# A change to a kernel

A Trainium2 kernel in raw Bass. Each change is traced through the code before it is run; then its result is given, and at the end why.

## The inputs

From the reference program:

~~~python
kernel_name = 'mk_adj_ffn_d1_adj_r2_9a0968'
~~~

The reference program's inputs, by name, type and shape:

~~~text
x: float32 [512, 128]
adj: int32 [512, 512]
L0_gnn_h_neigh: float32 [512, 128]
L0_gnn_Wq: float32 [128, 128]
L0_gnn_bq: float32 [128]
L0_gnn_Wk: float32 [128, 128]
L0_gnn_bk: float32 [128]
L0_gnn_Wv: float32 [128, 128]
L0_gnn_bv: float32 [128]
L0_gnn_Wo: float32 [128, 128]
L0_gnn_bo: float32 [128]
L0_gnn_E: float32 [2, 128]
L0_ffn_w1s: float32 [255, 128]
L0_ffn_b1s: float32 [255]
L0_ffn_w2s: float32 [255, 128, 128]
L0_ffn_b2s: float32 [255, 128]
~~~

## The kernel

This version passes the check below.

~~~python
from contextlib import ExitStack
import concourse.bass as bass
from concourse import mybir
F32 = mybir.dt.float32
I32 = mybir.dt.int32
F16 = mybir.dt.float16
BF16 = mybir.dt.bfloat16
AX_X = mybir.AxisListType.X
ALU = mybir.AluOpType
ACT = mybir.ActivationFunctionType
P = 128
N_TOK = 512
N_NEIGH = 512
D = 128
HEADS = 8
DH = D // HEADS
TILES = N_TOK // P
NT = N_NEIGH // P
UNITS = TILES * HEADS
DEPTH = 7
LEVELS = DEPTH + 1
NODES = 2 ** LEVELS - 1
NODES_PAD = 2 ** LEVELS
LEAVES = 2 ** DEPTH
LEAF0 = LEAVES - 1
EPS = 1e-5
MASKED = 1e9
SCALE = float(DH) ** -0.5
RING = 4
W2_PARTS = 4
HALF = 4
STEP = 2 * HALF
BY_DVE = (2, 3)
BY_ACT = STEP - sum(BY_DVE)
SUMS = STEP
SUMMED_AFTER = ((), (0, 1), (2,), (3,))
STORED_AFTER = ((), (), (0, 1), (2, 3))
LAG = 2
PARTS = 3
PAIRS = ((0, 0), (0, 1), (0, 2), (1, 0), (1, 1), (2, 0))
STACK = len(PAIRS) * DH
K_RUNS = ((0, 3, 0), (3, 2, 0), (5, 1, 0))
Q_SLICES = ((0, P), (P, N_TOK))
GROUPS = ((0, 2), (2, 4))
TILE_SLICES = tuple((lo // P, hi // P) for lo, hi in Q_SLICES)
Q_RUNS = tuple((r, 1, pair[0]) for r, pair in enumerate(PAIRS))
BIASES = 2 * D + NODES
BV, BO, B1 = 0, D, 2 * D
def list_entries(nc, engine, nodes, at):
    at = nc.s_assert_within(at, 0, TILES * NODES_PAD - STEP,
                            skip_runtime_bounds_check_because="at is a multiple of STEP inside the lists")
    _, found = nc.values_load_multi_w_load_instructions(
        nodes[0:1, bass.ds(at, STEP)], engines=(engine,), min_val=0, max_val=NODES,
        skip_runtime_bounds_check_because="entries are node numbers, NODES past the list's end")
    return found
def list_lengths(nc, engine, entries):
    _, lengths = nc.values_load_multi_w_load_instructions(
        entries[0:1, 0:TILES], engines=(engine,), min_val=STEP, max_val=NODES_PAD)
    return lengths
def tile_turns(nc, eng, lengths, nodes, turn, after):
    start = STEP
    for s in range(TILES):
        end = eng.snap(lengths[s] + start)
        with eng.Fori(start, end, STEP) as e:
            turn(s, list_entries(nc, eng.engine, nodes, e - start + s * NODES_PAD), e)
        after(s, end)
        start = end
def gnn_ffn_kernel(nc, x, adj, neigh_t, w_t, cols, rows, w1_t, w2_t, b2, k_parts, q_parts, x1_rows, out):
    with ExitStack() as ctx:
        def sb(name, shape, dt=F32):
            return ctx.enter_context(nc.sbuf_tensor(name, shape, dt))
        def ps(name):
            return ctx.enter_context(nc.psum_tensor(name, [P, 512], F32))
        def sem(name):
            return ctx.enter_context(nc.semaphore(name))
        def view(tensor, lo, size, dt, pattern, **dims):
            return tensor.rearrange("p a n -> p (a n)").bitcast(dt)[:, lo:lo + size].rearrange(pattern, **dims)
        w2 = sb("w2", [P, NODES_PAD, D])
        x_sb = sb("x_sb", [P, TILES, D])
        mask = sb("mask", [P, TILES, N_NEIGH], BF16)
        msg = sb("msg", [P, N_NEIGH])
        w_sb = sb("w_sb", [P, 4, D])
        col_sb = sb("col_sb", [P, 4])
        row_sb = sb("row_sb", [P, BIASES])
        w1_sb = sb("w1_sb", [P, NODES])
        b2_sb = sb("b2_sb", [P, 2, D])
        ident = sb("ident", [P, P])
        ones_h = sb("ones_h", [P, P], F16)
        before = sb("before", [P, P], F16)
        count_row = sb("count_row", [P, N_TOK], F16)
        tile_row = sb("tile_row", [P, TILES + 1])
        node_col = sb("node_col", [P, 2], F16)
        token_col = sb("token_col", [P, TILES], F16)
        mhalf = sb("mhalf", [P, TILES])
        stats = sb("stats", [P, TILES, 6])
        mv = sb("mv", [P, TILES, 2])
        veps = sb("veps", [P, TILES])
        rstd = sb("rstd", [P, TILES])
        row_pair = sb("row_pair", [P, 2, TILES * D])
        h_sb, o_sb = (row_pair[:, i, :].rearrange("p (t d) -> p t d", d=D) for i in range(2))
        h_t = sb("h_t", [P, N_TOK])
        early = sb("early", [P, 2 * HEADS + PARTS, N_NEIGH], BF16)
        k_st = early[:, 0:HEADS, :]
        q_st = early[:, HEADS:2 * HEADS, :]
        k_p = early[:, 2 * HEADS:, :]
        q_p = sb("q_p", [P, PARTS, N_TOK], BF16)
        v_st = sb("v_st", [P, NT, HEADS, PARTS, DH], BF16)
        prob = sb("prob", [P, RING, N_NEIGH])
        prob_t = sb("prob_t", [P, 2, 2, N_NEIGH], F16)
        negmax = sb("negmax", [P, TILES, HEADS])
        psums = sb("psums", [P, TILES, HEADS])
        live = sb("live", [P, TILES, HEADS])
        o_t = sb("o_t", [P, N_TOK])
        x1 = sb("x1", [P, TILES, D])
        sides = sb("sides", [P, TILES, LEAVES, 2], F16)
        path = sb("path", [P, TILES, NODES_PAD], F16)
        path_s = sb("path_s", [P, TILES, NODES_PAD], F16)
        picked = sb("picked", [P, TILES, LEVELS])
        picked_p = sb("picked_p", [P, TILES, PARTS, LEVELS], BF16)
        weight_s = sb("weight_s", [P, TILES, LEVELS])
        leaf_count = sb("leaf_count", [P, P], F16)
        pos = sb("pos", [P, TILES])
        from_tile = sb("from_tile", [P, TILES, TILES + 1], F16)
        coef = sb("coef", [P, TILES, NODES_PAD])
        turned_up = sb("turned_up", [1, TILES], I32)
        scaled_sb = sb("scaled_sb", [P, BY_ACT, D])
        active_h = sb("active_h", [P, 2, TILES], F16)
        active = sb("active", [P, 2 * TILES])
        rank = sb("rank", [P, 2 * TILES])
        counts_sb = sb("counts_sb", [P, 2, TILES + 1])
        entries = sb("entries", [1, TILES], I32)
        token_s = sb("token_s", [P, TILES], I32)
        adj_sb = prob[:].bitcast(I32)
        k_f, q_f, v_f = o_t[:], x1[:].rearrange("p t d -> p (t d)"), o_sb[:].rearrange("p t d -> p (t d)")
        perm = view(prob[:], 0, TILES * N_TOK, F16, "p (t s) -> p t s", s=N_TOK)
        chosen = view(prob[:], TILES * N_TOK, 2 * TILES * NODES_PAD, F16, "p (c k) -> p c k", c=2)
        nodes = view(row_pair[0:1], 0, TILES * NODES_PAD, I32, "p (a n) -> p (a n)", a=1)
        scores_b = view(mask[:], 0, TILES * NODES_PAD, F32, "p (t n) -> p t n", n=NODES_PAD)
        prod = prob_t[:].rearrange("p a b n -> p (a b n)").bitcast(F32).rearrange("p (t n) -> p t n", n=NODES_PAD)
        coef_t = prod.rearrange("p t n -> p (t n)").rearrange("p (c n) -> p c n", c=2)
        h_p = view(q_p[:], 0, TILES * 2 * D, F16, "p (t i d) -> p t i d", i=2, d=D)
        place_l = o_t[:].rearrange("p (t n) -> p t n", n=LEAVES)
        hs_t = msg
        acc = view(early[:], 0, (SUMS + 1) * TILES * D, F32, "p (j t d) -> p j t d", t=TILES, d=D)
        result = x1
        s_ps = ctx.enter_context(nc.psum_tensor("s_ps", [P, 4, 512], F32))
        score_ps = [s_ps[:, i, :] for i in range(2)]
        o_ps = [s_ps[:, 2 + i, 0:HEADS * PARTS * DH] for i in range(2)]
        turn_ps = [ps(f"turn_ps{i}") for i in range(2)]
        aux_ps = ps("aux_ps")
        misc_ps = ps("misc_ps")
        product_ps = [[s_ps[:, j, 0:D] for j in range(HALF)],
                      [b[:, 0:D] for b in (turn_ps[0], turn_ps[1], aux_ps, misc_ps)]]
        x_in, adj_in, w_in, neigh_in = sem("x_in"), sem("adj_in"), sem("w_in"), sem("neigh_in")
        col_in, row_in, b2_zero, b2_in, w1_in = (
            sem("col_in"), sem("row_in"), sem("b2_zero"), sem("b2_in"), sem("w1_in"))
        w2_in = [sem(f"w2_in{i}") for i in range(W2_PARTS)]
        consts, consts2, msg_ready, mask_ready = sem("consts"), sem("consts2"), sem("msg_ready"), sem("mask_ready")
        veps_ready, rstd_ready, h_ready, ht_ready = (
            sem("veps_ready"), sem("rstd_ready"), sem("h_ready"), sem("ht_ready"))
        x_biased, k_split, v_split = sem("x_biased"), sem("k_split"), sem("v_split")
        q_split, q_done, q_stacked = ([sem(f"{what}{i}") for i in range(len(Q_SLICES))]
                                      for what in ("q_split", "q_done", "q_stacked"))
        k_done, h_turned, v_done = sem("k_done"), sem("h_turned"), sem("v_done")
        k_out, q_out, k_stacked = sem("k_out"), sem("q_out"), sem("k_stacked")
        scored, masked, exped, turned, hi_moved, lo_moved, summed = (
            sem("scored"), sem("masked"), sem("exped"), sem("turned"), sem("hi_moved"), sem("lo_moved"),
            sem("summed"))
        o_moved = sem("o_moved")
        vstep = sem("vstep")
        live_ready, o_ready, o_turned, ot_ready, projected, x1_ready = (
            sem("live_ready"), sem("o_ready"), sem("o_turned"), sem("ot_ready"), sem("projected"), sem("x1_ready"))
        h_split, x1_out, node_scored, path_ready, leaves_counted, leaf_count_ready = (
            sem("h_split"), sem("x1_out"), sem("node_scored"), sem("path_ready"), sem("leaves_counted"),
            sem("leaf_count_ready"))
        placed, perm_ready, path_sorted, path_s_ready, h_sorted, hs_ready = (
            sem("placed"), sem("perm_ready"), sem("path_sorted"), sem("path_s_ready"), sem("h_sorted"),
            sem("hs_ready"))
        pos_ready, counts_moved, tokens_moved = sem("pos_ready"), sem("counts_moved"), sem("tokens_moved")
        tokens_sorted, counted, active_ready, ranked, chosen_ready, listed, lists_ready = (
            sem("tokens_sorted"), sem("counted"), sem("active_ready"), sem("ranked"), sem("chosen_ready"),
            sem("listed"), sem("lists_ready"))
        picked_ready, weighted, picked_split, weight_sorted, coef_ready, coef_turned, coef_t_ready = (
            sem("picked_ready"), sem("weighted"), sem("picked_split"), sem("weight_sorted"), sem("coef_ready"),
            sem("coef_turned"), sem("coef_t_ready"))
        x1_sorted, biased, bias_moved, acc_zero = (
            sem("x1_sorted"), sem("biased"), sem("bias_moved"), sem("acc_zero"))
        multiplied, multiplied_last, added, scaled, pooled = (
            [sem(f"{what}{half}") for half in range(2)]
            for what in ("multiplied", "multiplied_last", "added", "scaled", "pooled"))
        tile_done, stored = sem("tile_done"), sem("stored")
        block = ctx.enter_context(nc.Block())
        def stack(eng, dst, src, runs, stacked, lo=0, hi=512):
            parts = src.rearrange("i (c h) n -> (i c) h n", h=HEADS)
            for r, n, i in runs:
                eng.dma_start(dst[r * DH:(r + n) * DH, :, lo:hi], parts[i * DH:(i + n) * DH, :, lo:hi]).then_inc(stacked, 16)
        def by_act(half):
            first = (HALF - BY_DVE[0]) * half
            return [(first + j - BY_DVE[half], j) for j in range(BY_DVE[half], HALF)]
        @block.sync
        def _(sp):
            sp.dma_start(msg[:], neigh_t).then_inc(neigh_in, 16)
            sp.dma_start(x_sb[:], x.rearrange("(t p) d -> p t d", p=P)).then_inc(x_in, 16)
            sp.dma_start(adj_sb, adj.rearrange("(t p) n -> p t n", p=P)).then_inc(adj_in, 16)
            sp.wait_ge(k_split, 2 * PARTS)
            sp.dma_start(k_parts.rearrange("i p n -> p i n"), k_p[:]).then_inc(k_out, 16)
            for i, (lo, hi) in enumerate(Q_SLICES):
                sp.wait_ge(q_split[i], 2 * PARTS)
                sp.dma_start(q_parts.rearrange("i p n -> p i n")[:, :, lo:hi], q_p[:, :, lo:hi]).then_inc(q_out, 16)
                if i == 0:
                    sp.wait_ge(k_out, 16)
                    stack(sp, k_st, k_parts, K_RUNS, k_stacked)
                sp.wait_ge(q_out, 16 * (i + 1))
                stack(sp, q_st, q_parts, Q_RUNS, q_stacked[i], lo, hi)
            sp.wait_ge(k_stacked, 16 * len(K_RUNS))
            sp.wait_ge(b2_zero, 1)
            sp.dma_start(b2_sb[:, 0, :], b2[0:P, :]).then_inc(b2_in, 16)
            sp.dma_start(b2_sb[0:NODES - P, 1, :], b2[P:NODES, :]).then_inc(b2_in, 16)
            per = NODES_PAD // W2_PARTS
            for i in range(W2_PARTS):
                n0, n1 = i * per, min((i + 1) * per, NODES)
                sp.dma_start(w2[:, n0:n1, :], w2_t[:, n0 * D:n1 * D].rearrange("p (n o) -> p n o", o=D)
                             ).then_inc(w2_in[i], 16)
        @block.gpsimd
        def _(pool):
            nc.gpsimd.memset(ident[:], 0.0).then_inc(consts, 1)
            nc.gpsimd.memset(mhalf[:], -0.5).then_inc(consts, 1)
            pool.wait_ge(consts, 1)
            nc.gpsimd.affine_select(out=ident[:], in_=ident[:], compare_op=ALU.not_equal, fill=1.0,
                                    base=0, pattern=[[-1, P]], channel_multiplier=1).then_inc(consts, 1)
            nc.gpsimd.memset(b2_sb[:], 0.0).then_inc(b2_zero, 1)
            pool.wait_ge(consts, 3)
            for i, (t0, t1) in enumerate(TILE_SLICES):
                pool.wait_ge(veps_ready, i + 1)
                nc.gpsimd.tensor_tensor(rstd[:, t0:t1], veps[:, t0:t1], mhalf[:, t0:t1], ALU.pow
                                        ).then_inc(rstd_ready, 1)
            pool.wait_ge(row_in, 16)
            pool.wait_ge(h_ready, 2)
            nc.gpsimd.tensor_tensor(x_sb[:], x_sb[:], row_sb[:, BO:BO + D].unsqueeze(1).to_broadcast([P, TILES, D]),
                                    ALU.add).then_inc(x_biased, 1)
            for i in range(PARTS - 1):
                pool.wait_ge(v_split, 2 * i + 2)
                nc.gpsimd.tensor_tensor(v_f.rearrange("p (a c) -> p a c", c=DH),
                                        v_f.rearrange("p (a c) -> p a c", c=DH),
                                        v_st[:, :, :, i, :].rearrange("p m h c -> p (m h) c"),
                                        ALU.subtract).then_inc(v_split, 1)
            nc.gpsimd.memset(ones_h[:], 1.0).then_inc(consts2, 1)
            nc.gpsimd.memset(w2[:, NODES:NODES_PAD, :], 0.0).then_inc(consts2, 1)
            nc.gpsimd.memset(path[:], 0.0).then_inc(consts2, 1)
            nc.gpsimd.memset(before[:], 1.0).then_inc(consts2, 1)
            pool.wait_ge(consts2, 4)
            nc.gpsimd.memset(path[:, :, 0:1], 1.0).then_inc(consts2, 1)
            nc.gpsimd.affine_select(out=before[:], in_=before[:], compare_op=ALU.is_gt, fill=0.0,
                                    base=0, pattern=[[1, P]], channel_multiplier=-1).then_inc(consts2, 1)
            nc.gpsimd.iota(count_row[:], [[1, N_TOK]], base=0, channel_multiplier=0,
                           allow_small_or_imprecise_dtypes=True).then_inc(consts2, 1)
            nc.gpsimd.iota(tile_row[:], [[P, TILES + 1]], base=0, channel_multiplier=0,
                           allow_small_or_imprecise_dtypes=True).then_inc(consts2, 1)
            nc.gpsimd.iota(node_col[:], [[P, 2]], base=-NODES, channel_multiplier=1,
                           allow_small_or_imprecise_dtypes=True).then_inc(consts2, 1)
            nc.gpsimd.iota(token_col[:], [[P, TILES]], base=0, channel_multiplier=1,
                           allow_small_or_imprecise_dtypes=True).then_inc(consts2, 1)
            for i, (t0, t1) in enumerate(GROUPS):
                pool.wait_ge(veps_ready, 3 + i)
                nc.gpsimd.tensor_tensor(rstd[:, t0:t1], veps[:, t0:t1], mhalf[:, t0:t1], ALU.pow
                                        ).then_inc(rstd_ready, 1)
            pool.wait_ge(summed, UNITS)
            pool.wait_ge(lo_moved, UNITS)
            for i in range(len(Q_SLICES)):
                pool.wait_ge(q_stacked[i], 16 * len(Q_RUNS))
            pool.wait_ge(k_out, 16)
            nc.gpsimd.memset(acc[:, 1:SUMS], 0.0).then_inc(acc_zero, 1)
            for half in range(2):
                pool.sem_inc(pooled[half], STEP)
            pool.wait_ge(x1_out, 16)
            pool.wait_ge(tokens_moved, 1)
            for t in range(TILES):
                nc.gpsimd.indirect_dma_start(out=acc[:, 0, t, :], out_offset=None, in_=x1_rows,
                                             in_offset=bass.IndirectOffsetOnAxis(ap=token_s[:, t:t + 1], axis=0)
                                             ).then_inc(x1_sorted, 16)
            pool.wait_ge(lists_ready, 2)
            pool.wait_ge(acc_zero, 1)
            def pool_up(s, found, e):
                for half in range(2):
                    pool.wait_ge(scaled[half], e + STEP)
                    pool.wait_ge(pooled[half], e)
                    for i, j in by_act(half):
                        mine = acc[:, half * HALF + j, s, :]
                        ins = nc.gpsimd.tensor_tensor(mine, mine, scaled_sb[:, i, :], ALU.add)
                    ins.then_inc(pooled[half], STEP)
            def store(s, end):
                for tile in STORED_AFTER[s]:
                    pool.wait_ge(tile_done, tile + 1)
                    nc.gpsimd.indirect_dma_start(out=out, out_offset=bass.IndirectOffsetOnAxis(
                        ap=token_s[:, tile:tile + 1], axis=0), in_=result[:, tile, :], in_offset=None
                                                 ).then_inc(stored, 16)
            tile_turns(nc, pool, list_lengths(nc, pool.engine, entries), nodes, pool_up, store)
            pool.wait_ge(stored, 16 * TILES)
        @block.scalar
        def _(act):
            act.dma_start(col_sb[:], cols).then_inc(col_in, 16)
            act.dma_start(w_sb[:], w_t.rearrange("p (m o) -> p m o", m=4)).then_inc(w_in, 16)
            act.preload_act_table(ACT.Exp)
            act.dma_start(row_sb[:], rows.to_broadcast([P, BIASES])).then_inc(row_in, 16)
            act.dma_start(w1_sb[:], w1_t).then_inc(w1_in, 16)
            act.wait_ge(k_done, 1)
            nc.scalar.activation(k_f, aux_ps[:], ACT.Identity, bias=col_sb[:, 1:2]).then_inc(k_split, 1)
            for i in range(PARTS):
                act.wait_ge(k_split, 2 * i + 1)
                nc.scalar.activation(k_p[:, i, :], k_f, ACT.Copy).then_inc(k_split, 1)
            for i in range(PARTS):
                act.wait_ge(v_split, 2 * i + 1)
                nc.scalar.activation(v_st[:, :, :, i, :].rearrange("p m h c -> p (m h) c"),
                                     v_f.rearrange("p (a c) -> p a c", c=DH), ACT.Copy).then_inc(v_split, 1)
            for u in range(UNITS + LAG):
                if u >= LAG:
                    v = u - LAG
                    act.wait_ge(turned, v + 1)
                    if v >= 2:
                        act.wait_ge(summed, v - 1)
                    nc.scalar.activation(prob_t[:, v % 2, 0, :], turn_ps[v % 2][:], ACT.Copy).then_inc(hi_moved, 1)
                if u < UNITS:
                    t, h = divmod(u, HEADS)
                    act.wait_ge(masked, u + 1)
                    nc.scalar.activation(prob[:, u % RING, :], prob[:, u % RING, :], ACT.Exp,
                                         bias=negmax[:, t, h:h + 1], scale=-1.0,
                                         accum_out=psums[:, t, h:h + 1]).then_inc(exped, 1)
            act.preload_act_table(ACT.Gelu)
            for i, (t0, t1) in enumerate(GROUPS):
                act.wait_ge(o_turned, i + 1)
                nc.scalar.activation(o_t[:, t0 * P:t1 * P], turn_ps[i][:, t0 * P:t1 * P], ACT.Copy
                                     ).then_inc(ot_ready, 1)
            act.wait_ge(x1_ready, len(GROUPS))
            act.dma_start(x1_rows.rearrange("(t p) d -> p t d", p=P), x1[:]).then_inc(x1_out, 16)
            for i, (t0, t1) in enumerate(GROUPS):
                act.wait_ge(h_turned, 3 + i)
                nc.scalar.activation(h_t[:, t0 * P:t1 * P], turn_ps[i][:, t0 * P:t1 * P], ACT.Copy
                                     ).then_inc(ht_ready, 1)
            act.wait_ge(picked_ready, 1)
            nc.scalar.activation(picked[:], picked[:], ACT.Abs).then_inc(weighted, 1)
            act.wait_ge(weighted, 1)
            nc.scalar.activation(picked[:], picked[:], ACT.Gelu).then_inc(weighted, 1)
            act.wait_ge(path_sorted, 1)
            nc.scalar.activation(path_s[:], s_ps[:, 2:4, :].rearrange("p b (s n) -> p (b s) n", n=NODES_PAD),
                                 ACT.Copy).then_inc(path_s_ready, 1)
            act.wait_ge(listed, 1)
            nc.scalar.activation(nodes[:], s_ps[0:1, 0:2, :].rearrange("p a n -> p (a n)"), ACT.Copy,
                                 bias=float(NODES)).then_inc(lists_ready, 1)
            act.wait_ge(h_sorted, 1)
            nc.scalar.activation(hs_t[:], turn_ps[1][:], ACT.Copy).then_inc(hs_ready, 1)
            act.wait_ge(lists_ready, 2)
            lengths = list_lengths(nc, act.engine, entries)
            for c in range(2):
                act.wait_ge(coef_turned, c + 1)
                nc.scalar.activation(coef_t[:, c, :], (turn_ps[1], misc_ps)[c][:], ACT.Copy
                                     ).then_inc(coef_t_ready, 1)
            for half in range(2):
                act.sem_inc(scaled[half], STEP)
            def scale(s, found, e):
                for half in range(2):
                    act.wait_ge(multiplied_last[half], e)
                    act.wait_ge(pooled[half], e)
                    for i, j in by_act(half):
                        ins = nc.scalar.activation(scaled_sb[:, i, :], product_ps[half][j], ACT.Copy,
                                                   scale=coef[:, s, bass.ds(found[HALF * half + j], 1)])
                    ins.then_inc(scaled[half], STEP)
            def move_biases(s, end):
                if s < len(GROUPS):
                    t0, t1 = GROUPS[s]
                    act.wait_ge(biased, s + 1)
                    nc.scalar.activation(acc[:, SUMS, t0:t1], misc_ps[:, t0 * D:t1 * D].rearrange(
                        "p (t d) -> p t d", d=D), ACT.Copy).then_inc(bias_moved, 1)
            tile_turns(nc, act, lengths, nodes, scale, move_biases)
        @block.tensor
        def _(pe):
            def transposes(bank, src, done, t0=0, t1=TILES):
                for t in range(t0, t1):
                    last = nc.tensor.transpose(bank[:, t * P:(t + 1) * P], src[:, t, :], ident[:])
                last.then_inc(done, 1)
            pe.wait_ge(consts, 3)
            pe.wait_ge(w_in, 16)
            pe.wait_ge(msg_ready, 1)
            nc.tensor.matmul(aux_ps[:], w_sb[:, 1, :], msg[:], start=True, stop=True).then_inc(k_done, 1)
            for i, ((lo, hi), (t0, t1)) in enumerate(zip(Q_SLICES, TILE_SLICES)):
                pe.wait_ge(h_ready, i + 1)
                transposes(turn_ps[i], h_sb, h_turned, t0, t1)
                if i == 1:
                    for m in range(NT):
                        last = nc.tensor.matmul(turn_ps[0][:, m * D:(m + 1) * D], msg[:, m * P:(m + 1) * P],
                                                w_sb[:, 2, :], start=True, stop=True)
                    last.then_inc(v_done, 1)
                    pe.wait_ge(k_split, 1)
                pe.wait_ge(ht_ready, i + 1)
                nc.tensor.matmul((misc_ps, aux_ps)[i][:, 0:hi - lo], w_sb[:, 0, :], h_t[:, lo:hi],
                                 start=True, stop=True).then_inc(q_done[i], 1)
            def scores(u):
                t, h = divmod(u, HEADS)
                if u >= 2:
                    pe.wait_ge(masked, u - 1)
                if u == HEADS:
                    pe.wait_ge(q_stacked[1], 16 * len(Q_RUNS))
                nc.tensor.matmul(score_ps[u % 2], q_st[0:STACK, h, t * P:(t + 1) * P], k_st[0:STACK, h, :],
                                 start=True, stop=True).then_inc(scored, 1)
            def weighted_values(u):
                t, h = divmod(u, HEADS)
                pe.wait_ge(lo_moved, u + 1)
                if h == 0 and t >= 2:
                    pe.wait_ge(o_moved, t - 1)
                for i in range(2):
                    for m in range(NT):
                        last = nc.tensor.matmul(o_ps[t % 2][:, h * PARTS * DH:(h + 1) * PARTS * DH],
                                                prob_t[:, u % 2, i, m * P:(m + 1) * P],
                                                v_st[:, m, h].rearrange("p i c -> p (i c)"),
                                                start=(i == 0 and m == 0), stop=(i == 1 and m == NT - 1))
                last.then_inc(summed, 1)
            pe.wait_ge(k_stacked, 16 * len(K_RUNS))
            pe.wait_ge(q_stacked[0], 16 * len(Q_RUNS))
            scores(0)
            scores(1)
            for u in range(UNITS):
                if u + 2 < UNITS:
                    scores(u + 2)
                pe.wait_ge(exped, u + 1)
                if u >= 2:
                    pe.wait_ge(lo_moved, u - 1)
                if u == 0:
                    pe.wait_ge(v_split, 1)
                if u == 1:
                    pe.wait_ge(ht_ready, 2)
                for m in range(NT):
                    last = nc.tensor.transpose(turn_ps[u % 2][:, m * P:(m + 1) * P],
                                               prob[:, u % RING, m * P:(m + 1) * P], ident[:])
                last.then_inc(turned, 1)
                if u == LAG:
                    pe.wait_ge(v_split, 2 * PARTS)
                if u >= LAG:
                    weighted_values(u - LAG)
            for u in range(UNITS - LAG, UNITS):
                weighted_values(u)
            for i, (t0, t1) in enumerate(GROUPS):
                pe.wait_ge(o_ready, i + 1)
                transposes(turn_ps[i], o_sb, o_turned, t0, t1)
            for i, (t0, t1) in enumerate(GROUPS):
                pe.wait_ge(ot_ready, i + 1)
                for t in range(t0, t1):
                    last = nc.tensor.matmul((misc_ps, aux_ps)[i][:, t * D:(t + 1) * D], o_t[:, t * P:(t + 1) * P],
                                            w_sb[:, 3, :], start=True, stop=True)
                last.then_inc(projected, 1)
            for i, (t0, t1) in enumerate(GROUPS):
                pe.wait_ge(h_ready, 3 + i)
                transposes(turn_ps[i], h_sb, h_turned, t0, t1)
            pe.wait_ge(w1_in, 16)
            for i, (t0, t1) in enumerate(GROUPS):
                pe.wait_ge(ht_ready, 3 + i)
                for t in range(t0, t1):
                    last = nc.tensor.matmul(s_ps[:, i, (t - t0) * NODES_PAD:(t - t0) * NODES_PAD + NODES],
                                            h_t[:, t * P:(t + 1) * P], w1_sb[:], start=True, stop=True)
                last.then_inc(node_scored, 1)
            pe.wait_ge(consts2, 10)
            pe.wait_ge(path_ready, 1)
            for t in range(TILES):
                last = nc.tensor.matmul(aux_ps[:, 0:1], path[:, t, LEAF0:NODES], ones_h[:, 0:1],
                                        start=(t == 0), stop=(t == TILES - 1))
            last.then_inc(leaves_counted, 1)
            pe.wait_ge(leaf_count_ready, 1)
            for t in range(TILES):
                dst = turn_ps[0][:, t * LEAVES:(t + 1) * LEAVES]
                nc.tensor.matmul(dst, leaf_count[:], before[:], start=True, stop=False)
                for other in range(t):
                    nc.tensor.matmul(dst, ones_h[:], path[:, other, LEAF0:NODES], start=False, stop=False)
                last = nc.tensor.matmul(dst, before[:], path[:, t, LEAF0:NODES], start=False, stop=True)
            last.then_inc(placed, 1)
            def by_order(dst, s, values, stop=True):
                n = len(values(0))
                for t in range(TILES):
                    for i, value in enumerate(values(t)):
                        last = nc.tensor.matmul(dst, perm[:, t, s * P:(s + 1) * P], value,
                                                start=(t == 0 and i == 0), stop=(t == TILES - 1 and i == n - 1))
                return last
            pe.wait_ge(pos_ready, 1)
            for c in range(2):
                for t in range(TILES):
                    last = nc.tensor.matmul(aux_ps[:, c * (TILES + 1):(c + 1) * (TILES + 1)],
                                            path[:, t, c * P:(c + 1) * P], from_tile[:, t, :],
                                            start=(t == 0), stop=(t == TILES - 1))
            last.then_inc(counted, 1)
            pe.wait_ge(active_ready, 1)
            nc.tensor.matmul(misc_ps[:, 0:TILES], before[:], active_h[:, 0, :], start=True, stop=True)
            nc.tensor.matmul(misc_ps[:, TILES:2 * TILES], ones_h[:], active_h[:, 0, :], start=True, stop=False)
            nc.tensor.matmul(misc_ps[:, TILES:2 * TILES], before[:], active_h[:, 1, :], start=False, stop=True)
            for c in range(2):
                last = nc.tensor.matmul(misc_ps[0:1, 2 * TILES:3 * TILES], ones_h[:, 0:1], active_h[:, c, :],
                                        start=(c == 0), stop=(c == 1))
            last.then_inc(ranked, 1)
            pe.wait_ge(perm_ready, 1)
            for s in range(TILES):
                last = by_order(turn_ps[0][:, s:s + 1], s, lambda t: [token_col[:, t:t + 1]])
            last.then_inc(tokens_sorted, 1)
            for s in range(TILES):
                last = by_order(s_ps[:, 2 + s // 2, (s % 2) * NODES_PAD:(s % 2 + 1) * NODES_PAD], s,
                                lambda t: [path[:, t, :]])
            last.then_inc(path_sorted, 1)
            pe.wait_ge(chosen_ready, 1)
            for half in range(2):
                for c in range(2):
                    last = nc.tensor.matmul(s_ps[0:1, half, :], node_col[:, c:c + 1],
                                            chosen[:, c, half * 512:(half + 1) * 512],
                                            start=(c == 0), stop=(c == 1))
            last.then_inc(listed, 1)
            pe.wait_ge(picked_split, 2 * PARTS - 1)
            pe.wait_ge(counts_moved, 1)
            for s in range(TILES):
                last = by_order(aux_ps[:, s * PARTS * LEVELS:(s + 1) * PARTS * LEVELS], s,
                                lambda t: [picked_p[:, t].rearrange("p i l -> p (i l)")])
            last.then_inc(weight_sorted, 1)
            pe.wait_ge(h_split, 2)
            for t in range(TILES):
                for i in range(2):
                    last = nc.tensor.matmul(turn_ps[1][:], h_p[:, t, i, :], perm[:, t, :],
                                            start=(t == 0 and i == 0), stop=(t == TILES - 1 and i == 1))
            last.then_inc(h_sorted, 1)
            for i in range(W2_PARTS):
                pe.wait_ge(w2_in[i], 16)
            pe.wait_ge(b2_in, 32)
            pe.wait_ge(lists_ready, 2)
            lengths = list_lengths(nc, pe.engine, entries)
            pe.wait_ge(tokens_moved, 1)
            pe.wait_ge(hs_ready, 1)
            pe.wait_ge(coef_ready, 1)
            for c in range(2):
                transposes((turn_ps[1], misc_ps)[c], coef[:, :, c * P:(c + 1) * P], coef_turned)
            def products(s, found, e):
                for half in range(2):
                    pe.wait_ge(added[half], e)
                    if (s, half) == (0, 1):
                        pe.wait_ge(coef_t_ready, 2)
                    if half == 1 and 1 <= s <= len(GROUPS):
                        pe.wait_ge(bias_moved, s)
                    for j in range(HALF):
                        if j == BY_DVE[half]:
                            ins.then_inc(multiplied[half], STEP)
                            pe.wait_ge(scaled[half], e)
                        ins = nc.tensor.matmul(product_ps[half][j], hs_t[:, s * P:(s + 1) * P],
                                               w2[:, bass.ds(found[HALF * half + j], 1), :
                                                  ].rearrange("p n o -> p (n o)"), start=True, stop=True)
                    ins.then_inc(multiplied_last[half], STEP)
            def biases(s, end):
                if s < len(GROUPS):
                    pe.wait_ge(scaled[1], end)
                    for tile in range(*GROUPS[s]):
                        for c in range(2):
                            last = nc.tensor.matmul(misc_ps[:, tile * D:(tile + 1) * D],
                                                    coef_t[:, c, tile * P:(tile + 1) * P], b2_sb[:, c, :],
                                                    start=(c == 0), stop=(c == 1))
                    last.then_inc(biased, 1)
            tile_turns(nc, pe, lengths, nodes, products, biases)
        @block.vector
        def _(dve):
            steps = [0]
            def then(ins):
                steps[0] += 1
                ins.then_inc(vstep, 1)
                dve.wait_ge(vstep, steps[0])
            def statistics(src, t0=0, t1=TILES):
                for t in range(t0, t1):
                    ins = nc.vector.bn_stats(stats[:, t, :], src[:, t, :])
                then(ins)
                for t in range(t0, t1):
                    ins = nc.vector.bn_aggr(mv[:, t, :], stats[:, t, :])
                then(ins)
                nc.vector.tensor_scalar(veps[:, t0:t1], mv[:, t0:t1, 1], EPS, None, ALU.add).then_inc(veps_ready, 1)
            def normalise(src, nth, t0=0, t1=TILES):
                dve.wait_ge(rstd_ready, nth)
                for t in range(t0, t1):
                    ins = nc.vector.tensor_scalar(h_sb[:, t, :], src[:, t, :], mv[:, t, 0:1],
                                                  rstd[:, t:t + 1], ALU.subtract, ALU.mult)
                ins.then_inc(h_ready, 1)
            def split(src, parts, done, at=0):
                for i in range(len(parts)):
                    nc.vector.tensor_copy(parts[i], src).then_inc(done, 1)
                    at += 1
                    if i < len(parts) - 1:
                        dve.wait_ge(done, at)
                        nc.vector.tensor_tensor(src, src, parts[i], ALU.subtract).then_inc(done, 1)
                        at += 1
                        dve.wait_ge(done, at)
            for half in range(2):
                dve.sem_inc(added[half], STEP)
            dve.wait_ge(neigh_in, 16)
            dve.wait_ge(col_in, 16)
            nc.vector.tensor_scalar(msg[:], msg[:], col_sb[:, 3:4], None, ALU.add).then_inc(msg_ready, 1)
            dve.wait_ge(x_in, 16)
            for t0, t1 in TILE_SLICES:
                statistics(x_sb, t0, t1)
            def turn_back(i):
                lo, hi = Q_SLICES[i]
                dve.wait_ge(h_turned, i + 1)
                nc.vector.tensor_copy(h_t[:, lo:hi], turn_ps[i][:, lo:hi]).then_inc(ht_ready, 1)
            def key_rest(i):
                dve.wait_ge(k_split, 2 * i + 2)
                nc.vector.tensor_tensor(k_f, k_f, k_p[:, i, :], ALU.subtract).then_inc(k_split, 1)
            def query_parts(i):
                lo, hi = Q_SLICES[i]
                dve.wait_ge(q_done[i], 1)
                nc.vector.tensor_scalar(q_f[:, lo:hi], (misc_ps, aux_ps)[i][:, 0:hi - lo], col_sb[:, 0:1], -SCALE,
                                        ALU.add, ALU.mult).then_inc(q_split[i], 1)
                dve.wait_ge(q_split[i], 1)
                split(q_f[:, lo:hi], [q_p[:, j, lo:hi] for j in range(PARTS)], q_split[i], 1)
            normalise(x_sb, 1, *TILE_SLICES[0])
            key_rest(0)
            turn_back(0)
            normalise(x_sb, 2, *TILE_SLICES[1])
            key_rest(1)
            query_parts(0)
            turn_back(1)
            dve.wait_ge(v_done, 1)
            dve.wait_ge(row_in, 16)
            nc.vector.tensor_tensor(v_f.rearrange("p (m d) -> p m d", d=D),
                                    turn_ps[0][:].rearrange("p (m d) -> p m d", d=D),
                                    row_sb[:, BV:BV + D].unsqueeze(1).to_broadcast([P, NT, D]), ALU.add
                                    ).then_inc(v_split, 1)
            query_parts(1)
            dve.wait_ge(adj_in, 16)
            nc.vector.tensor_scalar(mask[:], adj_sb, 0.0, MASKED, ALU.is_equal, ALU.mult).then_inc(mask_ready, 1)
            dve.wait_ge(mask_ready, 1)
            for u in range(UNITS + LAG):
                if u < UNITS:
                    t, h = divmod(u, HEADS)
                    dve.wait_ge(scored, u + 1)
                    if u >= RING:
                        dve.wait_ge(turned, u - RING + 1)
                    nc.vector.tensor_tensor_reduce(out=prob[:, u % RING, :], in0=score_ps[u % 2],
                                                   in1=mask[:, t, :], scale=1.0, scalar=3.0e38,
                                                   op0=ALU.add, op1=ALU.min,
                                                   accum_out=negmax[:, t, h:h + 1]).then_inc(masked, 1)
                if u >= LAG:
                    v = u - LAG
                    dve.wait_ge(hi_moved, v + 1)
                    nc.vector.tensor_tensor(prob_t[:, v % 2, 1, :], turn_ps[v % 2][:], prob_t[:, v % 2, 0, :],
                                            ALU.subtract).then_inc(lo_moved, 1)
                if u >= HEADS + LAG + 1 and (u - LAG - 1) % HEADS == 0 or u == UNITS + LAG - 1:
                    t = (u - LAG - 1) // HEADS - 1 if u < UNITS + LAG - 1 else TILES - 1
                    dve.wait_ge(summed, HEADS * (t + 1))
                    nc.vector.tensor_reduce(o_sb[:, t, :].rearrange("p (h c) -> p h c", c=DH),
                                            o_ps[t % 2].rearrange("p (h i c) -> p h c i", i=PARTS, c=DH),
                                            AX_X, ALU.add).then_inc(o_moved, 1)
            dve.wait_ge(exped, UNITS)
            dve.wait_ge(masked, UNITS)
            nc.vector.reciprocal(psums[:], psums[:]).then_inc(live_ready, 1)
            nc.vector.tensor_scalar(live[:], negmax[:], 0.5 * MASKED, None, ALU.is_lt).then_inc(live_ready, 1)
            dve.wait_ge(live_ready, 2)
            then(nc.vector.tensor_tensor(live[:], live[:], psums[:], ALU.mult))
            dve.wait_ge(o_moved, TILES)
            by_head = o_sb[:].rearrange("p t (h c) -> p (t h) c", c=DH)
            scale = live[:].rearrange("p t h -> p (t h)").unsqueeze(2)
            for t0, t1 in GROUPS:
                part = by_head[:, t0 * HEADS:t1 * HEADS, :]
                nc.vector.tensor_tensor(part, part, scale[:, t0 * HEADS:t1 * HEADS, :].to_broadcast(
                    [P, (t1 - t0) * HEADS, DH]), ALU.mult).then_inc(o_ready, 1)
            dve.wait_ge(x_biased, 1)
            for i, (t0, t1) in enumerate(GROUPS):
                dve.wait_ge(projected, i + 1)
                nc.vector.tensor_tensor(x1[:, t0:t1], x_sb[:, t0:t1], (misc_ps, aux_ps)[i][:, t0 * D:t1 * D
                                        ].rearrange("p (t d) -> p t d", d=D), ALU.add).then_inc(x1_ready, 1)
                dve.wait_ge(x1_ready, i + 1)
                statistics(x1, t0, t1)
            for i, (t0, t1) in enumerate(GROUPS):
                normalise(x1, 3 + i, t0, t1)
            dve.wait_ge(h_ready, 4)
            nc.vector.tensor_copy(h_p[:, :, 0, :], h_sb[:]).then_inc(h_split, 1)
            dve.wait_ge(h_split, 1)
            nc.vector.tensor_tensor(h_p[:, :, 1, :], h_sb[:], h_p[:, :, 0, :], ALU.subtract).then_inc(h_split, 1)
            node_scores = s_ps[:, 0:2, :].rearrange("p b (t n) -> p (b t) n", n=NODES_PAD)
            b1 = row_sb[:, B1:].unsqueeze(1)
            dve.wait_ge(consts2, 10)
            for i, (t0, t1) in enumerate(GROUPS):
                dve.wait_ge(node_scored, i + 1)
                then(nc.vector.tensor_tensor(scores_b[:, t0:t1, 0:LEAF0], node_scores[:, t0:t1, 0:LEAF0],
                                             b1[:, :, 0:LEAF0].to_broadcast([P, t1 - t0, LEAF0]), ALU.add))
                nc.vector.tensor_scalar(sides[:, t0:t1, 0:LEAF0, 0], scores_b[:, t0:t1, 0:LEAF0], 0.0, None,
                                        ALU.is_le)
                ins = nc.vector.tensor_scalar(sides[:, t0:t1, 0:LEAF0, 1], scores_b[:, t0:t1, 0:LEAF0], 0.0, None,
                                              ALU.is_gt)
            then(ins)
            for l in range(DEPTH):
                n, at = 2 ** l, 2 ** l - 1
                child = path[:, :, 2 * at + 1:2 * at + 1 + 2 * n].rearrange("p t (n c) -> p t n c", c=2)
                ins = nc.vector.tensor_tensor(child, sides[:, :, at:at + n, :], path[:, :, at:at + n].unsqueeze(3
                                              ).to_broadcast([P, TILES, n, 2]), ALU.mult)
                if l < DEPTH - 1:
                    then(ins)
            ins.then_inc(path_ready, 1)
            dve.wait_ge(leaves_counted, 1)
            nc.vector.tensor_copy(leaf_count[:], aux_ps[:, 0:1].to_broadcast([P, P])).then_inc(leaf_count_ready, 1)
            then(nc.vector.tensor_tensor(scores_b[:, :, LEAF0:NODES], node_scores[:, :, LEAF0:NODES],
                                         b1[:, :, LEAF0:NODES].to_broadcast([P, TILES, LEAVES]), ALU.add))
            dve.wait_ge(path_ready, 1)
            then(nc.vector.tensor_tensor(prod[:, :, 0:NODES], scores_b[:, :, 0:NODES], path[:, :, 0:NODES],
                                         ALU.mult))
            dve.wait_ge(placed, 1)
            then(nc.vector.tensor_tensor(place_l, turn_ps[0][:].rearrange("p (t n) -> p t n", n=LEAVES),
                                         path[:, :, LEAF0:NODES], ALU.mult))
            then(nc.vector.tensor_reduce(pos[:], place_l, AX_X, ALU.add))
            nc.vector.tensor_tensor(from_tile[:], pos[:].unsqueeze(2).to_broadcast([P, TILES, TILES + 1]),
                                    tile_row[:].unsqueeze(1).to_broadcast([P, TILES, TILES + 1]), ALU.is_ge
                                    ).then_inc(pos_ready, 1)
            for t in range(TILES):
                ins = nc.vector.tensor_scalar(perm[:, t, :], count_row[:], pos[:, t:t + 1], None, ALU.is_equal)
            ins.then_inc(perm_ready, 1)
            dve.wait_ge(counted, 1)
            counts = aux_ps[:, 0:2 * (TILES + 1)].rearrange("p (c t) -> p c t", c=2)
            nc.vector.tensor_copy(counts_sb[:], counts).then_inc(counts_moved, 1)
            dve.wait_ge(counts_moved, 1)
            nc.vector.tensor_tensor(active_h[:], counts_sb[:, :, 0:TILES], counts_sb[:, :, 1:], ALU.is_gt
                                    ).then_inc(active_ready, 1)
            then(nc.vector.tensor_tensor(active[:].rearrange("p (c t) -> p c t", c=2), counts_sb[:, :, 0:TILES],
                                         counts_sb[:, :, 1:], ALU.is_gt))
            for l in range(LEVELS):
                ins = nc.vector.tensor_reduce(picked[:, :, l], prod[:, :, 2 ** l - 1:2 ** (l + 1) - 1], AX_X, ALU.add)
            ins.then_inc(picked_ready, 1)
            dve.wait_ge(tokens_sorted, 1)
            nc.vector.tensor_copy(token_s[:], turn_ps[0][:, 0:TILES]).then_inc(tokens_moved, 1)
            dve.wait_ge(ranked, 1)
            then(nc.vector.tensor_copy(rank[:], misc_ps[:, 0:2 * TILES]))
            for c in range(2):
                for s in range(TILES):
                    i = c * TILES + s
                    ins = nc.vector.tensor_scalar(chosen[:, c, s * NODES_PAD:(s + 1) * NODES_PAD],
                                                  count_row[:, 0:NODES_PAD], rank[:, i:i + 1],
                                                  active[:, i:i + 1], ALU.is_equal, ALU.mult)
            ins.then_inc(chosen_ready, 1)
            length = misc_ps[0:1, 2 * TILES:3 * TILES]
            then(nc.vector.tensor_scalar(turned_up[:], length, STEP - 1.0, None, ALU.add))
            nc.vector.tensor_scalar(entries[:], turned_up[:], -STEP, None, ALU.bitwise_and).then_inc(lists_ready, 1)
            dve.wait_ge(weighted, 2)
            split(picked[:], [picked_p[:, :, i, :] for i in range(PARTS)], picked_split)
            dve.wait_ge(weight_sorted, 1)
            parts = aux_ps[:, 0:TILES * PARTS * LEVELS].rearrange("p (s i l) -> p s l i", i=PARTS, l=LEVELS)
            then(nc.vector.tensor_reduce(weight_s[:], parts, AX_X, ALU.add))
            dve.wait_ge(path_s_ready, 1)
            for l in range(LEVELS):
                n = 2 ** l
                nc.vector.tensor_tensor(coef[:, :, n - 1:2 * n - 1], path_s[:, :, n - 1:2 * n - 1],
                                        weight_s[:, :, l:l + 1].to_broadcast([P, TILES, n]), ALU.mult)
            nc.vector.memset(coef[:, :, NODES:NODES_PAD], 0.0).then_inc(coef_ready, 1)
            dve.wait_ge(x1_sorted, 16 * TILES)
            dve.wait_ge(acc_zero, 1)
            dve.wait_ge(lists_ready, 2)
            lengths = list_lengths(nc, dve.engine, entries)
            def add_up(s, found, e):
                for half in range(2):
                    dve.wait_ge(multiplied[half], e)
                    dve.wait_ge(added[half], e)
                    for j in range(BY_DVE[half]):
                        mine = acc[:, half * HALF + j, s, :]
                        ins = nc.vector.scalar_tensor_tensor(
                            out=mine, in0=product_ps[half][j], scalar=coef[:, s, bass.ds(found[HALF * half + j], 1)],
                            in1=mine, op0=ALU.mult, op1=ALU.add)
                    ins.then_inc(added[half], STEP)
            def sum_up(s, end):
                if not SUMMED_AFTER[s]:
                    return
                for half in range(2):
                    dve.wait_ge(added[half], end)
                    dve.wait_ge(pooled[half], end)
                dve.wait_ge(bias_moved, min(s, len(GROUPS)))
                for tile in SUMMED_AFTER[s]:
                    nc.vector.tensor_reduce(result[:, tile, :], acc[:, :, tile, :].rearrange("p j d -> p d j"),
                                            AX_X, ALU.add).then_inc(tile_done, 1)
            tile_turns(nc, dve, lengths, nodes, add_up, sum_up)
_INS = ("x", "adj", "neigh_t", "w_t", "cols", "rows", "w1_t", "w2_t", "b2")
def kernel(**inputs):
    import numpy as np
    import concourse.bacc as bacc
    from concourse.bass_utils import run_bass_kernel_spmd as run
    g = {k: np.asarray(v) for k, v in inputs.items()}
    by_channel = np.arange(D).reshape(HEADS, DH).T.reshape(-1)
    wq, wk = g["L0_gnn_Wq"][by_channel], g["L0_gnn_Wk"][by_channel]
    bq, bk = g["L0_gnn_bq"][by_channel], g["L0_gnn_bk"][by_channel]
    laid = {
        "x": g["x"],
        "adj": g["adj"],
        "neigh_t": g["L0_gnn_h_neigh"].T,
        "w_t": np.concatenate([wq.T, wk.T, g["L0_gnn_Wv"].T, g["L0_gnn_Wo"].T], axis=1),
        "cols": np.stack([bq, bk, g["L0_gnn_E"][0], g["L0_gnn_E"][1]], axis=1),
        "rows": np.concatenate([g["L0_gnn_bv"], g["L0_gnn_bo"], g["L0_ffn_b1s"]])[None],
        "w1_t": g["L0_ffn_w1s"].T,
        "w2_t": g["L0_ffn_w2s"].transpose(1, 0, 2).reshape(D, NODES * D),
        "b2": g["L0_ffn_b2s"],
    }
    nc = bacc.Bacc("TRN2", target_bir_lowering=False, num_devices=1)
    arrays, args = {}, []
    for name in _INS:
        a = np.ascontiguousarray(laid[name])
        arrays[f"in_{name}"] = a
        args.append(nc.dram_tensor(f"in_{name}", a.shape, mybir.dt.from_np(a.dtype), kind="ExternalInput").ap())
    for name in ("k_parts", "q_parts"):
        args.append(nc.dram_tensor(name, (PARTS, D, 512), BF16, kind="Internal").ap())
    args.append(nc.dram_tensor("x1_rows", (N_TOK, D), F32, kind="Internal").ap())
    args.append(nc.dram_tensor("out_x", (N_TOK, D), F32, kind="ExternalOutput").ap())
    gnn_ffn_kernel(nc, *args)
    result = run(nc, [arrays], core_ids=[0])
    return result.results[0]["out_x"]
~~~

## The check

Each version is built for the chip and then run in the instruction-level simulator with its race detector on. The run must end, and the outputs must be finite and agree with the reference within bounds. A version can fail by a data race, a semaphore race, a deadlock, NaN or inf, wrong values, a read of memory that it has not written, or a refusal by the build. The simulator fills memory that was never written with NaN and refuses most reads of bytes that still belong to an earlier tile.

## Change 1, to the kernel above

~~~diff
--- before.py
+++ after.py
@@ -210,8 +210,8 @@
                 if i == 0:
                     sp.wait_ge(k_out, 16)
                     stack(sp, k_st, k_parts, K_RUNS, k_stacked)
-                sp.wait_ge(q_out, 16 * (i + 1))
-                stack(sp, q_st, q_parts, Q_RUNS, q_stacked[i], lo, hi)
+            sp.wait_ge(q_out, 16 * len(Q_SLICES))
+            stack(sp, q_st, q_parts, Q_RUNS, q_stacked[1], *Q_SLICES[1])
             sp.wait_ge(k_stacked, 16 * len(K_RUNS))
             sp.wait_ge(b2_zero, 1)
             sp.dma_start(b2_sb[:, 0, :], b2[0:P, :]).then_inc(b2_in, 16)
@@ -312,6 +312,9 @@
                 act.wait_ge(v_split, 2 * i + 1)
                 nc.scalar.activation(v_st[:, :, :, i, :].rearrange("p m h c -> p (m h) c"),
                                      v_f.rearrange("p (a c) -> p a c", c=DH), ACT.Copy).then_inc(v_split, 1)
+                if i == 1:
+                    act.wait_ge(q_out, 16)
+                    stack(act, q_st, q_parts, Q_RUNS, q_stacked[0], *Q_SLICES[0])
             for u in range(UNITS + LAG):
                 if u >= LAG:
                     v = u - LAG
~~~

### Trace

1. The hunks.
 - Sync hunk: in the `Q_SLICES` loop, `sp.wait_ge(q_out, 16 * (i + 1))` and the stacking of slice i into `q_st` are removed. After the loop stand one wait for `q_out` 32 and the stack of slice 1 (columns 128:512) on `q_stacked[1]`.
 - Scalar hunk: in the `v_st` loop, after the copy with i == 1, there is a wait for `q_out` 16, then six DMAs `q_parts` → `q_st`, columns 0:128, on `q_stacked[0]`.

2. SP by hand.
 - i=0: wait `q_split[0]` 6, issue Q0 (`q_p[:, :, 0:128]` to DRAM, `q_out` +16), wait `k_out` 16, issue three `K_RUNS` DMAs.
 - i=1: wait `q_split[1]` 6, issue Q1 (128:512, `q_out` +16).
 - Then wait for 32 and issue six stacks.
 - Previously the wait for 16 stood between Q0 and Q1, so Q1 could add nothing until Q0 had landed. Now nothing on SP between the two issues names `q_out`.

3. Counts. `query_parts` adds 1, then `split` adds copy, subtract, copy, subtract, copy, which makes 6 = `2 * PARTS`. `q_out` totals 32, so SP's last wait covers both transfers. Each `q_stacked[i]` receives 6 × 16 = 96, which is what the PE and Pool wait for. These totals are unchanged.

4. Do the moved stacks suit their queue and bytes? They are plain BF16 copies DRAM → SBUF issued from ACT, with no cast or transpose. Run r fills partitions 16r to 16r+15 of `q_st`, columns 0:128, from the 128 rows of one part. ACT and SP write disjoint columns of `q_st`, and `early` has no earlier user whose bytes matter. `acc` reuses it only after Pool waits for both `q_stacked` totals. This closes on shapes and waits.

5. Can ACT's new wait block the machine? ACT reaches it after v copies 0 and 1.
 - The first needs `v_split` 1 from DVE and the second needs 3 from Pool.
 - Q0 needs `q_split[0]`, which follows q projection 0 on the PE and DVE work, and SP's earlier wait for `k_split` 6. It needs nothing that ACT issues after the new wait.
 - ACT's `k_split` copies come earlier in its stream.
 - The PE takes `v_split` 6 only at u == LAG, while `scores(0)` needs `q_stacked[0]`, issued by then.
 There is no cycle.

6. Which increments can satisfy `act.wait_ge(q_out, 16)`? Only Q0's are meant. Can Q1 be in flight before that wait passes? Q1 needs `q_split[1]` 6, which comes from `query_parts(1)`.
 - That DVE call follows `v_done`, the v add (`v_split` 1) and `q_done[1]`.
 - `q_done[1]` needs `ht_ready` 2 and `k_split` 1.
 None of these depends on ACT having passed the new wait, nor on Q0 completing. `k_out` 16 concerns another transfer, issued before Q0. So Q0 and Q1 may be outstanding together.

7. Does one queue's order save it? Both DMAs are issued from SP. The Trainium skill's page "DMA: Bandwidth & Descriptors" says completion is not FIFO per issuing engine: each participating SDMA engine posts its own +1. It warns that two DMAs in flight on one semaphore can let a lower threshold pass before the first has fully landed. Here 10 increments from Q0 and 6 from Q1 would release ACT at 16. The doubt is not closed: the threshold 16 no longer identifies Q0.

8. What follows from an early release? ACT's six DMAs read `q_parts[..., 0:128]` in DRAM, which Q0 may still be writing. Stale rows would reach `q_st` and the scores of tile 0. The unordered DRAM access is a consequence of the ambiguous wait.

9. Other multi-DMA semaphores are waited for only at their full total: `b2_in` 32, `k_stacked` 48, `q_stacked` 96, `x1_sorted` 64, `stored` 64. SP's wait for `q_out` 32 is also a full total. The ACT wait for half of `q_out` is the only partial one among these.

10. Weighing. Operands, totals and progress hold. The standing fault is the wait for 16 on `q_out`, which increments of two mutually unordered DMAs can meet. It exists in the ordering graph whatever timing occurs, and it precedes the DRAM read that it should guard. The forecast is a semaphore race, with a data race on `q_parts` as the second reading. A pass remains possible only if the detector treats one queue's transfers as completing in order.

Verdict before the run: it fails with a semaphore race (chance of passing: 14 in 100).

### Result

The version failed with a semaphore race.

~~~text
SemaphoreRace: SP (I-64) increments semaphore 134:q_out from 16 to 32 and is not ordered after Activation (I-390)'s wait for it >= 16, which can be met by SP (I-58) (incremented it to 16) and also by this update: on hardware the wait may pass after either.
~~~

## Trying a fix

Steps 6 and 7 found this. SP (I-58) is Q0's transfer, SP (I-64) is Q1's, and Activation (I-390) is ACT's wait for 134:q_out >= 16. A repair can give each slice its own count; restoring the wait between issues would undo the overlap.

~~~diff
--- before.py
+++ after.py
@@ -163,5 +163,6 @@
                                       for what in ("q_split", "q_done", "q_stacked"))
         k_done, h_turned, v_done = sem("k_done"), sem("h_turned"), sem("v_done")
-        k_out, q_out, k_stacked = sem("k_out"), sem("q_out"), sem("k_stacked")
+        k_out, k_stacked = sem("k_out"), sem("k_stacked")
+        q_out = [sem(f"q_out{i}") for i in range(len(Q_SLICES))]
         scored, masked, exped, turned, hi_moved, lo_moved, summed = (
             sem("scored"), sem("masked"), sem("exped"), sem("turned"), sem("hi_moved"), sem("lo_moved"),
@@ -207,9 +208,10 @@
             for i, (lo, hi) in enumerate(Q_SLICES):
                 sp.wait_ge(q_split[i], 2 * PARTS)
-                sp.dma_start(q_parts.rearrange("i p n -> p i n")[:, :, lo:hi], q_p[:, :, lo:hi]).then_inc(q_out, 16)
+                sp.dma_start(q_parts.rearrange("i p n -> p i n")[:, :, lo:hi], q_p[:, :, lo:hi]).then_inc(q_out[i], 16)
                 if i == 0:
                     sp.wait_ge(k_out, 16)
                     stack(sp, k_st, k_parts, K_RUNS, k_stacked)
-            sp.wait_ge(q_out, 16 * len(Q_SLICES))
+            for done in q_out:
+                sp.wait_ge(done, 16)
             stack(sp, q_st, q_parts, Q_RUNS, q_stacked[1], *Q_SLICES[1])
             sp.wait_ge(k_stacked, 16 * len(K_RUNS))
@@ -314,5 +316,5 @@
                                      v_f.rearrange("p (a c) -> p a c", c=DH), ACT.Copy).then_inc(v_split, 1)
                 if i == 1:
-                    act.wait_ge(q_out, 16)
+                    act.wait_ge(q_out[0], 16)
                     stack(act, q_st, q_parts, Q_RUNS, q_stacked[0], *Q_SLICES[0])
             for u in range(UNITS + LAG):
~~~

Each q_out semaphore now receives 16 from one DMA, so ACT's wait for `q_out[0]` is a full total and orders its reads after Q0. SP still waits for both transfers before stacking slice 1. The kernel uses one more semaphore, about 97 of its own. The remaining risk is a hidden conflict between the two stacks on different queues, but their columns of `q_st` and `q_parts` are disjoint. Chance of passing: 92 in 100.

The patched version passed the check.

The run confirms that one semaphore per store removes the ambiguity; the patched version was not run on a chip. It cures the fault and keeps the change: Q1 can still be issued before Q0 has landed, and ACT still stacks slice 0. SP's wait on `q_out[0]` is more than its slice-1 stack needs, but the change's wait for 32 already asked for both. No other printed wait stops at a partial DMA count.

## Why change 1 failed

An increment that a `wait_ge` did not count, but that could also meet it, must be ordered after that wait, or after the increments that the wait counted. Before the change, SP's own `sp.wait_ge(q_out, 16 * (i + 1))` stood between the two stores. It was the only wait for 16 on `q_out`, and it gave both orders: Q1's increment came after that wait and after Q0's increment. In the change neither order holds between Q1's increment and ACT's wait. The Trainium skill's page "DMA: Bandwidth & Descriptors" gives the hardware ground. On a chip, ACT could copy stale `q_parts` columns 0:128 into `q_st` (not run).

The trace in hindsight. Steps 6 and 7 decided it, and both hold. Recounted, the values of step 3 hold for the failing version: 6 per `q_split`, 32 on `q_out`, 96 per `q_stacked`; so does the 48 on `k_stacked` in step 9.

The result settles step 10's doubt: for the wait on `q_out` the checker does not take the increments of these two stores of one queue as landing in order. The stale DRAM read of step 8 was named as a consequence; the patched version closes it with `act.wait_ge(q_out[0], 16)`.

To carry over. When a wait between two DMAs that share a semaphore is removed or moved to another engine, check each wait for a partial count. The later DMA's increment must be ordered after that wait, or after the earlier DMA's increments that the wait counts; either order is enough.
